# A change to a kernel

A Trainium2 kernel in raw Bass. Each change is traced through the code before it is run; then its result is given, and at the end why.

## The inputs

From the reference program:

~~~python
kernel_name = 'mk_flamingo_gated_d1_seqx_r8_53bad9'
~~~

The reference program's inputs, by name, type and shape:

~~~text
x: float32 [8, 128, 512]
ctx_4096: float32 [8, 128, 512]
mask_BxSxS2_bk0: bool [8, 128, 128]
g_xattn: float32 [1]
g_ffn: float32 [1]
L0_xattn_position_bias: float32 [32, 128, 128]
L0_xattn_ln_weight: float32 [512]
L0_xattn_w_q: float32 [4096, 512]
L0_xattn_w_k: float32 [4096, 512]
L0_xattn_w_v: float32 [4096, 512]
L0_xattn_w_out: float32 [512, 4096]
L0_ffn_lora_A: float32 [8, 16, 512]
L0_ffn_lora_B: float32 [8, 512, 16]
L0_ffn_W: float32 [512, 512]
L0_ffn_bias: float32 [512]
L0_ffn_lora_weights: float32 [8]
~~~

## The kernel

This version passes the check below.

~~~python
import concourse.bass as bass
from concourse import mybir
from contextlib import ExitStack
FP32 = mybir.dt.float32
FP32R = mybir.dt.float32r
U8 = mybir.dt.uint8
ALU = mybir.AluOpType
ACT = mybir.ActivationFunctionType
AX = mybir.AxisListType
B, S, D = 8, 128, 512
H, DH = 32, 128
P = 128
NC = D // P
HB = B // 2
HT = HB * S
PAIRS = H // 2
N_LORA, RANK = 8, 16
EPS = 1e-5
LORA_SCALE = 2.0
MASKED = 1e30
def gated_block(nc, x, ctx_t, mask, g_xattn, g_ffn, bias, ln_w, wq, wk, wv, wo,
                lora_a, lora_bt, w_t, ffn_bias, lora_w, out):
    stack = ExitStack()
    with stack:
        def sb(name, shape, dt=FP32):
            return stack.enter_context(nc.sbuf_tensor(name, shape, dt))
        def ps(name):
            return stack.enter_context(nc.psum_tensor(name, [P, 512], FP32))
        def sem(name):
            return stack.enter_context(nc.semaphore(name))
        x_tok = sb("x_tok", [P, B, D])
        acc = sb("acc", [P, B, D])
        xn_hi = sb("xn_hi", [P, NC, B * S], FP32R)
        xn_lo = sb("xn_lo", [P, NC, B * S], FP32R)
        cx_hi = sb("cx_hi", [P, NC, B * S], FP32R)
        cx_lo = sb("cx_lo", [P, NC, B * S], FP32R)
        wqk_stage = sb("wqk_stage", [P, 2, 2, D])
        wqk_hi = sb("wqk_hi", [P, 2, 2, D], FP32R)
        wqk_lo = sb("wqk_lo", [P, 2, 2, D], FP32R)
        wv_stage = sb("wv_stage", [P, NC, 2 * DH])
        wv_hi = sb("wv_hi", [P, NC, 2 * DH], FP32R)
        wv_lo = sb("wv_lo", [P, NC, 2 * DH], FP32R)
        wo_stage = sb("wo_stage", [P, 2, D])
        wo_hi = sb("wo_hi", [P, 2, D], FP32R)
        wo_lo = sb("wo_lo", [P, 2, D], FP32R)
        q_t = sb("q_t", [P, HT])
        k_t = sb("k_t", [P, HT])
        v_tok = sb("v_tok", [P, 2, HB, 2 * DH])
        at_hi = sb("at_hi", [P, 2, HT], FP32R)
        at_lo = sb("at_lo", [P, 2, HT], FP32R)
        scores = sb("scores", [P, HB, S])
        prob = sb("prob", [P, HB, S])
        prob_t = sb("prob_t", [P, HT])
        bias_stage = sb("bias_stage", [P, 2, S])
        bias_mask = sb("bias_mask", [P, 2, HB, S])
        mask_u8 = sb("mask_u8", [P, B, S], U8)
        mask_add = sb("mask_add", [P, B, S])
        row_used = sb("row_used", [P, B])
        row_best = sb("row_best", [P, B])
        neg_max_t = sb("neg_max_t", [P, HB])
        row_sum = sb("row_sum", [P, HB])
        row_inv = sb("row_inv", [P, HB])
        ident = sb("ident", [P, P])
        neg_half = sb("neg_half", [P, B])
        ln_w_b = sb("ln_w_b", [P, D])
        ffn_bias_b = sb("ffn_bias_b", [P, D])
        bn = sb("bn", [P, B, 6])
        mean_var = sb("mean_var", [P, B, 2])
        norm_v = sb("norm_v", [P, 6, B])
        gate_in = sb("gate_in", [P, 2])
        gate = sb("gate", [P, 2])
        lora_w_col = sb("lora_w_col", [P, 1])
        lora_a_sb = sb("lora_a_sb", [P, D])
        lora_b_sb = sb("lora_b_sb", [P, D])
        wf_hi = sb("wf_hi", [P, NC, D], FP32R)
        wf_lo = sb("wf_lo", [P, NC, D], FP32R)
        wf = wqk_stage[:, :, :, :].rearrange("p a b n -> p (a b) n")
        ve, rstd, neg_mean, rms_sq, rms_in, rms = (norm_v[:, i, :] for i in range(6))
        ps_s, ps_q, ps_k, ps_t, ps_pv, ps_z = (ps(n) for n in ("ps_s", "ps_q", "ps_k", "ps_t", "ps_pv", "ps_z"))
        ps_x = [ps("ps_x0"), ps("ps_x1")]
        ps_f = [ps_q, ps_k]
        x_in = [sem(f"x_in{t}") for t in range(B)]
        cx_first_in = [sem(f"cx_first_in{c}") for c in range(NC)]
        cx_second_in, first_k_in = sem("cx_second_in"), sem("first_k_in")
        wqk_in = [sem(f"wqk_in{j}") for j in range(2)]
        wv_in, wo_in, bias_in, mask_in = sem("wv_in"), sem("wo_in"), sem("bias_in"), sem("mask_in")
        gate_ld, ln_w_in, lora_in, wf_in = sem("gate_ld"), sem("ln_w_in"), sem("lora_in"), sem("wf_in")
        out_stored = sem("out_stored")
        cx_hi_done, cx_first_split, cx_second_split = sem("cx_hi_done"), sem("cx_first_split"), sem("cx_second_split")
        first_k_hi, first_k_split, first_v_rest = sem("first_k_hi"), sem("first_k_split"), sem("first_v_rest")
        wqk_hi_done = [sem(f"wqk_hi_done{j}") for j in range(2)]
        wqk_split = [sem(f"wqk_split{j}") for j in range(2)]
        wv_hi_done, wv_split, wo_hi_done, wo_split = (sem(n) for n in ("wv_hi_done", "wv_split", "wo_hi_done", "wo_split"))
        consts = sem("consts")
        stats_done, rstd_ready, y_done, xs_done = (sem(n) for n in ("stats_done", "rstd_ready", "y_done", "xs_done"))
        z_turned, z_hi_done, z_split = sem("z_turned"), sem("z_hi_done"), sem("z_split")
        pool_step, vec_step = sem("pool_step"), sem("vec_step")
        q_done, q_copied, k_done, k_copied = (sem(n) for n in ("q_done", "q_copied", "k_done", "k_copied"))
        s_done, bm_ready, s_biased, neg_max, exp_done, row_inv_done, row_scale, p_norm = (
            sem(n) for n in ("s_done", "bm_ready", "s_biased", "neg_max", "exp_done", "row_inv_done", "row_scale", "p_norm"))
        t_done, pt_copied, pv_done, at_hi_done, at_split = (sem(n) for n in ("t_done", "pt_copied", "pv_done", "at_hi_done", "at_split"))
        v_done, v_copied = sem("v_done"), sem("v_copied")
        o_done, o_added = sem("o_done"), sem("o_added")
        gate_ready, mask_ready, used_ready = sem("gate_ready"), sem("mask_ready"), sem("used_ready")
        lora_scaled, m_done, m_added, m_hi_done, m_split = (sem(n) for n in ("lora_scaled", "m_done", "m_added", "m_hi_done", "m_split"))
        bias_gated, x2_done, z_normed, x2_biased, f_done, f_out = (
            sem(n) for n in ("bias_gated", "x2_done", "z_normed", "x2_biased", "f_done", "f_out"))
        block = stack.enter_context(nc.Block())
        def as_f32(ap):
            return ap.bitcast(FP32)
        ctx_stage = [v_tok[:, :, :, :].rearrange("p s b n -> p (s b n)").rearrange("p (c n) -> p c n", c=NC),
                     acc[:, HB:B, :]]
        xs = [lora_a_sb, lora_b_sb]
        def turned(n):
            return ps_z if n % 2 == 0 else ps_x[1] if n < B else ps_s
        def tokens(t):
            return slice(t * S, (t + 1) * S)
        def half(s):
            return slice(s * HT, (s + 1) * HT)
        @block.sync
        def _(sp):
            def load_wqk(p, j):
                sp.dma_start(wqk_stage[:, j, 0, :], wq[2 * p + j]).then_inc(wqk_in[j], 16)
                sp.dma_start(wqk_stage[:, j, 1, :], wk[2 * p + j]).then_inc(wqk_in[j], 16)
            sp.dma_start(ctx_stage[0][:, 0, :], ctx_t[0, :, 0, :]).then_inc(cx_first_in[0], 16)
            sp.dma_start(wqk_stage[:, 0, 1, :], wk[0]).then_inc(first_k_in, 16)
            for c in range(1, NC):
                sp.dma_start(ctx_stage[0][:, c, :], ctx_t[0, :, c, :]).then_inc(cx_first_in[c], 16)
            sp.dma_start(wv_stage[:, :, :], wv[0]).then_inc(wv_in, 16)
            for t in range(HB):
                sp.dma_start(x_tok[:, t, :], x[t]).then_inc(x_in[t], 16)
            load_wqk(0, 1)
            sp.dma_start(ln_w_b[:, :], ln_w.partition_broadcast(P)).then_inc(ln_w_in, 16)
            sp.dma_start(wqk_stage[:, 0, 0, :], wq[0]).then_inc(wqk_in[0], 16)
            sp.dma_start(mask_u8[:, :, :], mask).then_inc(mask_in, 16)
            sp.dma_start(bias_stage[:, :, :], bias[0]).then_inc(bias_in, 16)
            sp.dma_start(ctx_stage[1], ctx_t[1]).then_inc(cx_second_in, 16)
            for t in range(HB, B):
                sp.dma_start(x_tok[:, t, :], x[t]).then_inc(x_in[t], 16)
            sp.dma_start(wo_stage[:, :, :], wo[0]).then_inc(wo_in, 16)
            sp.dma_start(gate_in[:, 0:1], g_xattn.partition_broadcast(P)).then_inc(gate_ld, 16)
            sp.dma_start(gate_in[:, 1:2], g_ffn.partition_broadcast(P)).then_inc(gate_ld, 16)
            sp.dma_start(ffn_bias_b[:, :], ffn_bias.partition_broadcast(P)).then_inc(gate_ld, 16)
            def prefetch(p):
                sp.wait_ge(wv_split, p + 1)
                sp.dma_start(wv_stage[:, :, :], wv[p + 1]).then_inc(wv_in, 16)
                for j in range(2):
                    sp.wait_ge(wqk_split[j], p + 1)
                    load_wqk(p + 1, j)
                sp.wait_ge(wo_split, p + 1)
                sp.dma_start(wo_stage[:, :, :], wo[p + 1]).then_inc(wo_in, 16)
                sp.wait_ge(bm_ready, 4 * p + 4)
                sp.dma_start(bias_stage[:, :, :], bias[p + 1]).then_inc(bias_in, 16)
            sp.wait_ge(first_v_rest, 1)
            prefetch(0)
            sp.wait_ge(z_turned, B)
            sp.dma_start(lora_a_sb[:, :], lora_a).then_inc(lora_in, 16)
            sp.dma_start(lora_b_sb[:, :], lora_bt).then_inc(lora_in, 16)
            sp.dma_start(lora_w_col[:, :], lora_w).then_inc(lora_in, 16)
            with sp.Fori(1, PAIRS - 1) as p:
                prefetch(p)
            for j in range(2):
                sp.wait_ge(wqk_split[j], PAIRS)
            sp.dma_start(wf, w_t).then_inc(wf_in, 16)
            for t in range(B):
                sp.wait_ge(f_out, t + 1)
                sp.dma_start(out[t], acc[:, t, :]).then_inc(out_stored, 16)
            sp.wait_ge(out_stored, 16 * B)
        @block.gpsimd
        def _(pool):
            step = [0]
            def link(ins):
                step[0] += 1
                ins.then_inc(pool_step, 1)
                pool.wait_ge(pool_step, step[0])
            g = nc.gpsimd
            link(g.memset(ident[:, :], 0.0))
            link(g.affine_select(out=ident[:, :], in_=ident[:, :], compare_op=ALU.not_equal, fill=1.0,
                                 base=0, pattern=[[-1, P]], channel_multiplier=1))
            g.memset(neg_half[:, :], -0.5).then_inc(consts, 1)
            pool.wait_ge(consts, 1)
            def norm_scales(s):
                h = slice(s * HB, (s + 1) * HB)
                pool.wait_ge(stats_done, (s + 1) * HB)
                mean, var = mean_var[:, h, 0], mean_var[:, h, 1]
                link(g.tensor_scalar(ve[:, h], var, EPS, None, ALU.add))
                link(g.tensor_tensor(out=rstd[:, h], in0=ve[:, h], in1=neg_half[:, h], op=ALU.pow))
                link(g.tensor_tensor(out=neg_mean[:, h], in0=mean, in1=rstd[:, h], op=ALU.mult))
                link(g.tensor_scalar(neg_mean[:, h], neg_mean[:, h], -1.0, None, ALU.mult))
                link(g.tensor_tensor(out=rms_sq[:, h], in0=var, in1=rstd[:, h], op=ALU.mult))
                link(g.tensor_tensor(out=rms_sq[:, h], in0=rms_sq[:, h], in1=rstd[:, h], op=ALU.mult))
                link(g.tensor_scalar(rms_in[:, h], rms_sq[:, h], EPS, None, ALU.add))
                g.tensor_tensor(out=rms[:, h], in0=rms_in[:, h], in1=neg_half[:, h], op=ALU.pow).then_inc(rstd_ready, 1)
            def bias_and_mask(p, k):
                s, j = k // 2, k % 2
                if k == 0:
                    pool.wait_ge(bias_in, 16 * (p + 1))
                if not (isinstance(p, int) and 4 * p + k < 2):
                    pool.wait_ge(s_biased, 4 * p + k - 1)
                g.tensor_tensor(out=bias_mask[:, j, :, :],
                                in0=bias_stage[:, j, :].unsqueeze(1).to_broadcast([P, HB, S]),
                                in1=mask_add[:, s * HB:(s + 1) * HB, :], op=ALU.add).then_inc(bm_ready, 1)
            pool.wait_ge(wv_hi_done, 1)
            g.tensor_tensor(out=wv_lo[:, NC // 2:, :], in0=wv_stage[:, NC // 2:, :],
                            in1=as_f32(wv_hi[:, NC // 2:, :]), op=ALU.subtract).then_inc(first_v_rest, 1)
            norm_scales(0)
            pool.wait_ge(mask_in, 16)
            g.tensor_scalar(mask_add[:, :, :], mask_u8[:, :, :], MASKED, -MASKED, ALU.mult, ALU.add).then_inc(mask_ready, 1)
            pool.wait_ge(mask_ready, 1)
            bias_and_mask(0, 0)
            for c in range(NC):
                pool.wait_ge(cx_hi_done, NC + c + 1)
                g.tensor_tensor(out=cx_lo[:, c, half(1)], in0=ctx_stage[1][:, c, :],
                                in1=as_f32(cx_hi[:, c, half(1)]), op=ALU.subtract).then_inc(cx_second_split, 1)
            norm_scales(1)
            for k in range(1, 4):
                bias_and_mask(0, k)
            with pool.Fori(1, PAIRS - 1) as p:
                for k in range(4):
                    bias_and_mask(p, k)
            pool.wait_ge(lora_in, 48)
            g.tensor_scalar(lora_b_sb[:, :], lora_b_sb[:, :], lora_w_col[:, 0:1], LORA_SCALE,
                            ALU.mult, ALU.mult).then_inc(lora_scaled, 1)
            pool.wait_ge(gate_ready, 1)
            g.tensor_scalar(ffn_bias_b[:, :], ffn_bias_b[:, :], gate[:, 1:2], 1.0,
                            ALU.mult, ALU.mult).then_inc(bias_gated, 1)
            pool.wait_ge(bias_gated, 1)
            for k in range(4):
                bias_and_mask(PAIRS - 1, k)
            def x2_scale(t):
                pool.wait_ge(x2_done, t + 1)
                link(g.tensor_scalar(ve[:, t:t + 1], mean_var[:, t, 1:2], EPS, None, ALU.add))
                link(g.tensor_tensor(out=rstd[:, t:t + 1], in0=ve[:, t:t + 1], in1=neg_half[:, 0:1], op=ALU.pow))
                g.tensor_scalar(neg_mean[:, t:t + 1], mean_var[:, t, 0:1], rstd[:, t:t + 1], -1.0,
                                ALU.mult, ALU.mult).then_inc(rstd_ready, 1)
            def x2_bias(t):
                pool.wait_ge(z_normed, t + 1)
                g.tensor_tensor(out=x_tok[:, t, :], in0=x_tok[:, t, :], in1=ffn_bias_b[:, :],
                                op=ALU.add).then_inc(x2_biased, 1)
            x2_scale(0)
            for t in range(1, B):
                x2_scale(t)
                x2_bias(t - 1)
            x2_bias(B - 1)
        @block.tensor
        def _(pe):
            def three(o, l_hi, l_lo, r_hi, r_lo, start, stop):
                nc.tensor.matmul(o, l_hi, r_hi, start=start, stop=False)
                nc.tensor.matmul(o, l_hi, r_lo, start=False, stop=False)
                return nc.tensor.matmul(o, l_lo, r_hi, start=False, stop=stop)
            def project(k, key, arriving=False):
                s, j = k // 2, k % 2
                o, r_hi, r_lo = (ps_k, cx_hi, cx_lo) if key else (ps_q, xn_hi, xn_lo)
                for c in range(NC):
                    if arriving:
                        pe.wait_ge(cx_first_split, c + 1)
                    w = slice(c * DH, (c + 1) * DH)
                    last = three(o[:, :], wqk_hi[:, j, int(key), w], wqk_lo[:, j, int(key), w],
                                 r_hi[:, c, half(s)], r_lo[:, c, half(s)], c == 0, c == NC - 1)
                last.then_inc(k_done if key else q_done, 1)
            def values(s):
                for i in range(2):
                    for b in (2 * i, 2 * i + 1):
                        o = ps_x[i][:, (b % 2) * 2 * DH:(b % 2 + 1) * 2 * DH]
                        for c in range(NC):
                            last = three(o, cx_hi[:, c, tokens(s * HB + b)], cx_lo[:, c, tokens(s * HB + b)],
                                         wv_hi[:, c, :], wv_lo[:, c, :], c == 0, c == NC - 1)
                    last.then_inc(v_done, 1)
            def turn(src, n, ready):
                pe.wait_ge(ready, n % B + 1)
                if n >= 2:
                    pe.wait_ge(z_split, n - 1)
                else:
                    pe.wait_ge(v_copied, 2)
                for c in range(NC):
                    last = nc.tensor.transpose(turned(n)[:, c * P:(c + 1) * P], src[:, c * P:(c + 1) * P], ident[:, :])
                last.then_inc(z_turned, 1)
            def out_tile(p, k, b):
                first = 8 * p - 4 + 2 * k
                if b == 0:
                    pe.wait_ge(wo_split, p + (k > 0))
                    pe.wait_ge(at_split, 4 * p + k)
                if b < 2 and k < 4:
                    pe.wait_ge(v_copied, 4 * p + k + 2)
                else:
                    pe.wait_ge(o_added, first + b - 1)
                for j in range(2):
                    last = three(ps_x[b % 2][:, :], at_hi[:, j, tokens(b)], at_lo[:, j, tokens(b)],
                                 wo_hi[:, j, :], wo_lo[:, j, :], j == 0, j == 1)
                last.then_inc(o_done, 1)
            def score(p, k):
                u = 4 * p + k
                pe.wait_ge(q_copied, u + 1)
                pe.wait_ge(k_copied, u + 1)
                if not (isinstance(u, int) and u == 0):
                    pe.wait_ge(s_biased, u)
                for b in range(HB):
                    last = nc.tensor.matmul(ps_s[:, tokens(b)], q_t[:, tokens(b)], k_t[:, tokens(b)], start=True, stop=True)
                last.then_inc(s_done, 1)
            def turn_probs(p, k):
                u = 4 * p + k
                pe.wait_ge(p_norm, u + 1)
                for b in range(HB):
                    last = nc.tensor.transpose(ps_t[:, tokens(b)], prob[:, b, :], ident[:, :])
                last.then_inc(t_done, 1)
            def attend(p, k):
                u, s, j = 4 * p + k, k // 2, k % 2
                pe.wait_ge(pt_copied, u + 1)
                if j == 0:
                    pe.wait_ge(v_copied, 4 * p + 2 * s + 2)
                if not (isinstance(u, int) and u == 0):
                    pe.wait_ge(at_split, u)
                for b in range(HB):
                    last = nc.tensor.matmul(ps_pv[:, tokens(b)], v_tok[:, s, b, j * DH:(j + 1) * DH],
                                            prob_t[:, tokens(b)], start=True, stop=True)
                last.then_inc(pv_done, 1)
            def unit(p, k, first=False, last=False):
                score(p, k)
                if not (last and k == 3):
                    nk = (k + 1) % 4
                    pe.wait_ge(wqk_split[nk % 2], p + 1 + (k == 3))
                    if first and k == 1:
                        pe.wait_ge(z_split, B)
                        pe.wait_ge(cx_second_split, NC)
                    project(nk, False)
                    if not (first and k == 0):
                        project(nk, True)
                if first and k == 0:
                    turn(xs[0], HB, xs_done)
                if last and k < 2:
                    merge(2 * k)
                turn_probs(p, k)
                if last and k < 2:
                    merge(2 * k + 1)
                if k % 2 == 0:
                    if not (first and k == 0):
                        for b in range(HB):
                            out_tile(p, k, b)
                elif not (last and k == 3):
                    pe.wait_ge(wv_split, p + 1 + (k == 3))
                    if not (first and k == 1):
                        pe.wait_ge(o_added, 8 * p + 2 * (k - 1))
                    values((k // 2 + 1) % 2)
                attend(p, k)
            def merge(c):
                if c == 0:
                    pe.wait_ge(lora_scaled, 1)
                else:
                    pe.wait_ge(m_added, c)
                nc.tensor.matmul(ps_z[:, :], lora_a_sb[:, c * P:(c + 1) * P], lora_b_sb[:, :],
                                 start=True, stop=True).then_inc(m_done, 1)
            def ffn(t):
                pe.wait_ge(z_split, B + t + 1)
                if t == 0:
                    pe.wait_ge(m_split, NC)
                if t >= 2:
                    pe.wait_ge(f_out, t - 1)
                for c in range(NC):
                    last = three(ps_f[t % 2][:, :], xn_hi[:, c, tokens(t)], xn_lo[:, c, tokens(t)],
                                 wf_hi[:, c, :], wf_lo[:, c, :], c == 0, c == NC - 1)
                last.then_inc(f_done, 1)
            pe.wait_ge(first_k_split, 1)
            project(0, True, arriving=True)
            pe.wait_ge(wv_split, 1)
            pe.wait_ge(first_v_rest, 1)
            values(0)
            pe.wait_ge(consts, 1)
            turn(xs[0], 0, xs_done)
            turn(xs[1], 1, xs_done)
            pe.wait_ge(wqk_split[1], 1)
            pe.wait_ge(k_copied, 1)
            project(1, True)
            turn(xs[0], 2, xs_done)
            turn(xs[1], 3, xs_done)
            pe.wait_ge(wqk_split[0], 1)
            pe.wait_ge(z_split, HB)
            project(0, False)
            unit(0, 0, first=True)
            for t in range(HB + 1, B):
                turn(xs[t % 2], t, xs_done)
            for k in range(1, 4):
                unit(0, k, first=True)
            with pe.Fori(1, PAIRS - 1) as p:
                for k in range(4):
                    unit(p, k)
            p = PAIRS - 1
            for k in range(2):
                unit(p, k, last=True)
            def turn_z(t):
                turn(acc[:, t, :], B + t, z_normed)
            score(p, 2)
            project(3, False)
            project(3, True)
            turn_probs(p, 2)
            score(p, 3)
            for b in range(HB):
                out_tile(p, 2, b)
            attend(p, 2)
            turn_probs(p, 3)
            turn_z(0)
            attend(p, 3)
            turn_z(1)
            ffn(0)
            for b in range(HB):
                out_tile(p, 4, b)
            for t in range(2, B):
                turn_z(t)
                ffn(t - 1)
            ffn(B - 1)
        @block.scalar
        def _(act):
            a = nc.scalar
            def z_hi(n):
                act.wait_ge(z_turned, n + 1)
                a.copy(xn_hi[:, :, tokens(n % B)], turned(n)[:, :].rearrange("p (c n) -> p c n", c=NC)).then_inc(z_hi_done, 1)
            def copy_q(u):
                act.wait_ge(q_done, u + 1)
                if not (isinstance(u, int) and u == 0):
                    act.wait_ge(s_done, u)
                a.copy(q_t[:, :], ps_q[:, :]).then_inc(q_copied, 1)
            def copy_k(u):
                act.wait_ge(k_done, u + 1)
                if not (isinstance(u, int) and u == 0):
                    act.wait_ge(s_done, u)
                a.copy(k_t[:, :], ps_k[:, :]).then_inc(k_copied, 1)
            def copy_v(blocks, s):
                for i in range(2):
                    act.wait_ge(v_done, 2 * blocks + i + 1)
                    a.copy(v_tok[:, s, 2 * i:2 * i + 2, :].rearrange("p b n -> p (b n)"), ps_x[i][:, :]).then_inc(v_copied, 1)
            def attended_hi(u, j):
                act.wait_ge(pv_done, u + 1)
                a.copy(at_hi[:, j, :], ps_pv[:, :]).then_inc(at_hi_done, 1)
            def exps(u):
                act.wait_ge(neg_max, u + 1)
                if not (isinstance(u, int) and u == 0):
                    act.wait_ge(t_done, u)
                for b in range(HB):
                    last = a.activation(prob[:, b, :], scores[:, b, :], ACT.Exp, bias=neg_max_t[:, b:b + 1],
                                        scale=1.0, accum_out=row_sum[:, b:b + 1])
                last.then_inc(exp_done, 1)
            def copy_pt(u):
                act.wait_ge(t_done, u + 1)
                if not (isinstance(u, int) and u == 0):
                    act.wait_ge(pv_done, u)
                a.copy(prob_t[:, :], ps_t[:, :]).then_inc(pt_copied, 1)
            def hi_wqk(n, j, used):
                act.wait_ge(wqk_in[j], 32 * n - 16 * (j == 0))
                if used is not None:
                    act.wait_ge(k_done, used)
                a.copy(wqk_hi[:, j, :, :], wqk_stage[:, j, :, :]).then_inc(wqk_hi_done[j], 1)
            def hi_wv(n, used):
                act.wait_ge(wv_in, 16 * n)
                if used is not None:
                    act.wait_ge(v_done, used)
                a.copy(wv_hi[:, :, :], wv_stage[:, :, :]).then_inc(wv_hi_done, 1)
            def hi_wo(n, used):
                act.wait_ge(wo_in, 16 * n)
                if used is not None:
                    act.wait_ge(o_done, used)
                a.copy(wo_hi[:, :, :], wo_stage[:, :, :]).then_inc(wo_hi_done, 1)
            def hi_cx(s, c):
                act.wait_ge(cx_second_in if s else cx_first_in[c], 16)
                a.copy(cx_hi[:, c, half(s)], ctx_stage[s][:, c, :]).then_inc(cx_hi_done, 1)
            def layer_norm(t):
                a.activation(acc[:, t, :], x_tok[:, t, :], ACT.Identity, bias=neg_mean[:, t:t + 1],
                             scale=rstd[:, t:t + 1]).then_inc(y_done, 1)
            def weights_hi(p, k, first):
                if k == 1:
                    hi_wo(p + 1, None if first else 8 * p)
                if k == 2:
                    hi_wqk(p + 2, 0, 4 * p + 3)
                    hi_wv(p + 2, 4 * p + 4)
                if k == 3:
                    hi_wqk(p + 2, 1, 4 * p + 4)
            def unit(p, k, first=False, last=False):
                u = 4 * p + k
                if not (first and k == 0):
                    attended_hi(u - 1, (k + 1) % 2)
                exps(u)
                if not (last and k > 1):
                    weights_hi(p, k, first)
                if not (last and k == 3):
                    copy_q(u + 1)
                    copy_k(u + 1)
                if last and k < 2:
                    merged_hi(2 * k)
                copy_pt(u)
                if last and k < 2:
                    merged_hi(2 * k + 1)
                if k % 2 == 1 and not (last and k == 3):
                    copy_v(2 * p + (k + 1) // 2, (k // 2 + 1) % 2)
            def merged_hi(c):
                act.wait_ge(m_added, c + 1)
                a.copy(wf_hi[:, c, :], wf[:, c, :]).then_inc(m_hi_done, 1)
            hi_cx(0, 0)
            act.wait_ge(first_k_in, 16)
            a.copy(wqk_hi[:, 0, 1, :], wqk_stage[:, 0, 1, :]).then_inc(first_k_hi, 1)
            for c in range(1, NC):
                hi_cx(0, c)
            hi_wv(1, None)
            copy_k(0)
            hi_wqk(1, 1, None)
            act.wait_ge(rstd_ready, 1)
            layer_norm(0)
            layer_norm(1)
            layer_norm(2)
            layer_norm(3)
            act.wait_ge(wqk_in[0], 16)
            a.copy(wqk_hi[:, 0, 0, :], wqk_stage[:, 0, 0, :]).then_inc(wqk_hi_done[0], 1)
            copy_v(0, 0)
            for t in range(HB):
                z_hi(t)
            for c in range(NC):
                hi_cx(1, c)
            copy_q(0)
            act.wait_ge(rstd_ready, 2)
            for t in range(HB, B):
                act.wait_ge(cx_second_split, t - HB + 1)
                layer_norm(t)
            act.wait_ge(gate_ld, 48)
            a.activation(gate[:, :], gate_in[:, :], ACT.Tanh).then_inc(gate_ready, 1)
            unit(0, 0, first=True)
            for t in range(HB, B):
                z_hi(t)
            for k in range(1, 4):
                unit(0, k, first=True)
            with act.Fori(1, PAIRS - 1) as p:
                for k in range(4):
                    unit(p, k)
            p = PAIRS - 1
            for k in range(2):
                unit(p, k, last=True)
            def norm_z(t):
                act.wait_ge(rstd_ready, 2 + t + 1)
                a.activation(acc[:, t, :], x_tok[:, t, :], ACT.Identity, bias=neg_mean[:, t:t + 1],
                             scale=rstd[:, t:t + 1]).then_inc(z_normed, 1)
            u = 4 * p + 2
            attended_hi(u - 1, 1)
            exps(u)
            copy_q(u + 1)
            copy_k(u + 1)
            copy_pt(u)
            exps(u + 1)
            norm_z(0)
            attended_hi(u, 0)
            copy_pt(u + 1)
            z_hi(B)
            norm_z(1)
            attended_hi(u + 1, 1)
            z_hi(B + 1)
            for t in range(2, 6):
                norm_z(t)
            z_hi(B + 2)
            norm_z(6)
            z_hi(B + 3)
            norm_z(7)
            for t in range(4, B):
                z_hi(B + t)
        @block.vector
        def _(dve):
            v = nc.vector
            step = [0]
            def link(ins):
                step[0] += 1
                ins.then_inc(vec_step, 1)
                dve.wait_ge(vec_step, step[0])
            def stats(t):
                link(v.bn_stats(bn[:, t, :], x_tok[:, t, :]))
                return v.bn_aggr(mean_var[:, t, :], bn[:, t, :])
            def z_lo(n):
                dve.wait_ge(z_hi_done, n + 1)
                o = xn_lo[:, :, tokens(n % B)]
                v.tensor_tensor(o, turned(n)[:, :].rearrange("p (c n) -> p c n", c=NC),
                                as_f32(xn_hi[:, :, tokens(n % B)]), ALU.subtract).then_inc(z_split, 1)
            def scale_x(t):
                dve.wait_ge(y_done, t + 1)
                if t == 0:
                    dve.wait_ge(ln_w_in, 16)
                if t >= 2:
                    dve.wait_ge(z_turned, t - 1)
                v.scalar_tensor_tensor(out=xs[t % 2][:, :], in0=acc[:, t, :], scalar=rms[:, t:t + 1],
                                       in1=ln_w_b[:, :], op0=ALU.mult, op1=ALU.mult).then_inc(xs_done, 1)
            def lo(hi_done, n, out_lo, whole, hi, done):
                dve.wait_ge(hi_done, n)
                v.tensor_tensor(out_lo, whole, as_f32(hi), ALU.subtract).then_inc(done, 1)
            def lo_wqk(n, j):
                lo(wqk_hi_done[j], n, wqk_lo[:, j, :, :], wqk_stage[:, j, :, :], wqk_hi[:, j, :, :], wqk_split[j])
            def lo_wv(n):
                lo(wv_hi_done, n, wv_lo[:, :, :], wv_stage[:, :, :], wv_hi[:, :, :], wv_split)
            def lo_wo(n):
                lo(wo_hi_done, n, wo_lo[:, :, :], wo_stage[:, :, :], wo_hi[:, :, :], wo_split)
            def attended_lo(u, j):
                lo(at_hi_done, u + 1, at_lo[:, j, :], ps_pv[:, :], at_hi[:, j, :], at_split)
            def softmax_in(u, j):
                dve.wait_ge(s_done, u + 1)
                dve.wait_ge(bm_ready, u + 1)
                if not (isinstance(u, int) and u == 0):
                    dve.wait_ge(exp_done, u)
                v.tensor_tensor(scores[:, :, :], ps_s[:, :].rearrange("p (b n) -> p b n", b=HB),
                                bias_mask[:, j, :, :], ALU.add).then_inc(s_biased, 1)
                dve.wait_ge(s_biased, u + 1)
                v.tensor_reduce(neg_max_t[:, :], scores[:, :, :], AX.X, ALU.max, negate=True).then_inc(neg_max, 1)
            def softmax_out(u, s):
                dve.wait_ge(exp_done, u + 1)
                v.reciprocal(row_inv[:, :], row_sum[:, :]).then_inc(row_inv_done, 1)
                dve.wait_ge(row_inv_done, u + 1)
                v.tensor_tensor(row_inv[:, :], row_inv[:, :], row_used[:, s * HB:(s + 1) * HB], ALU.mult).then_inc(row_scale, 1)
                dve.wait_ge(row_scale, u + 1)
                v.tensor_tensor(prob[:, :, :], prob[:, :, :],
                                row_inv[:, :].unsqueeze(2).to_broadcast([P, HB, S]), ALU.mult).then_inc(p_norm, 1)
            def add_out(done, s, b):
                dve.wait_ge(o_done, done + 1)
                t = s * HB + b
                v.tensor_tensor(acc[:, t, :], ps_x[b % 2][:, :], acc[:, t, :], ALU.add).then_inc(o_added, 1)
            def unit(p, k, first=False, last=False):
                u, s, j = 4 * p + k, k // 2, k % 2
                softmax_in(u, j)
                if first and k == 0:
                    scale_x(4)
                else:
                    attended_lo(u - 1, 1 - j)
                softmax_out(u, s)
                if k == 1:
                    lo_wo(p + 1)
                if k == 2 and not last:
                    lo_wqk(p + 2, 0)
                    lo_wv(p + 2)
                if k == 3 and not last:
                    lo_wqk(p + 2, 1)
                if last and k < 2:
                    merged(2 * k)
                    merged(2 * k + 1)
                if j == 0 and not (first and k == 0):
                    for b in range(HB):
                        add_out(8 * p - 4 + 2 * k + b, 1 - s, b)
            def merged(c):
                if c == 0:
                    dve.wait_ge(wf_in, 16)
                dve.wait_ge(m_done, c + 1)
                v.tensor_tensor(wf[:, c, :], ps_z[:, :], wf[:, c, :], ALU.add).then_inc(m_added, 1)
                lo(m_hi_done, c + 1, wf_lo[:, c, :], wf[:, c, :], wf_hi[:, c, :], m_split)
            def lo_cx(c):
                lo(cx_hi_done, c + 1, cx_lo[:, c, half(0)], ctx_stage[0][:, c, :], cx_hi[:, c, half(0)], cx_first_split)
            lo_cx(0)
            lo(first_k_hi, 1, wqk_lo[:, 0, 1, :], wqk_stage[:, 0, 1, :], wqk_hi[:, 0, 1, :], first_k_split)
            for c in range(1, NC):
                lo_cx(c)
            lo(wv_hi_done, 1, wv_lo[:, :NC // 2, :], wv_stage[:, :NC // 2, :], wv_hi[:, :NC // 2, :], wv_split)
            for t in range(HB):
                dve.wait_ge(x_in[t], 16)
                stats(t).then_inc(stats_done, 1)
            lo_wqk(1, 1)
            scale_x(0)
            scale_x(1)
            lo(wqk_hi_done[0], 1, wqk_lo[:, 0, 0, :], wqk_stage[:, 0, 0, :], wqk_hi[:, 0, 0, :], wqk_split[0])
            z_lo(0)
            scale_x(2)
            z_lo(1)
            scale_x(3)
            z_lo(2)
            z_lo(3)
            for t in range(HB, B):
                dve.wait_ge(x_in[t], 16)
                stats(t).then_inc(stats_done, 1)
            dve.wait_ge(mask_ready, 1)
            link(v.tensor_reduce(row_best[:, :], mask_add[:, :, :], AX.X, ALU.max))
            v.tensor_scalar(row_used[:, :], row_best[:, :], -0.5 * MASKED, None, ALU.is_ge).then_inc(used_ready, 1)
            dve.wait_ge(used_ready, 1)
            unit(0, 0, first=True)
            scale_x(5)
            z_lo(4)
            scale_x(6)
            z_lo(5)
            scale_x(7)
            z_lo(6)
            z_lo(7)
            for k in range(1, 4):
                unit(0, k, first=True)
            with dve.Fori(1, PAIRS - 1) as p:
                for k in range(4):
                    unit(p, k)
            p = PAIRS - 1
            for k in range(2):
                unit(p, k, last=True)
            def gate_x(t):
                dve.wait_ge(o_added, 8 * PAIRS - 8 + t + 1)
                link(v.scalar_tensor_tensor(out=x_tok[:, t, :], in0=acc[:, t, :], scalar=gate[:, 0:1],
                                            in1=x_tok[:, t, :], op0=ALU.mult, op1=ALU.add))
                stats(t).then_inc(x2_done, 1)
            def result(t):
                dve.wait_ge(f_done, t + 1)
                dve.wait_ge(x2_biased, t + 1)
                v.scalar_tensor_tensor(out=acc[:, t, :], in0=ps_f[t % 2][:, :], scalar=gate[:, 1:2],
                                       in1=x_tok[:, t, :], op0=ALU.mult, op1=ALU.add).then_inc(f_out, 1)
            def last_out(b):
                add_out(8 * PAIRS - 4 + b, 1, b)
            def first_out(b):
                add_out(8 * PAIRS - 8 + b, 0, b)
            u = 4 * p + 2
            softmax_in(u, 0)
            attended_lo(u - 1, 1)
            softmax_out(u, 1)
            softmax_in(u + 1, 1)
            first_out(0)
            gate_x(0)
            softmax_out(u + 1, 1)
            first_out(1)
            first_out(2)
            gate_x(1)
            first_out(3)
            attended_lo(u, 0)
            gate_x(2)
            z_lo(B)
            attended_lo(u + 1, 1)
            z_lo(B + 1)
            gate_x(3)
            result(0)
            last_out(0)
            gate_x(4)
            last_out(1)
            gate_x(5)
            last_out(2)
            last_out(3)
            z_lo(B + 2)
            gate_x(6)
            result(1)
            z_lo(B + 3)
            gate_x(7)
            result(2)
            for t in range(4, B):
                z_lo(B + t)
                result(t - 1)
            result(B - 1)
def kernel(x, ctx_4096, mask_BxSxS2_bk0, g_xattn, g_ffn, L0_xattn_position_bias, L0_xattn_ln_weight,
           L0_xattn_w_q, L0_xattn_w_k, L0_xattn_w_v, L0_xattn_w_out, L0_ffn_lora_A, L0_ffn_lora_B,
           L0_ffn_W, L0_ffn_bias, L0_ffn_lora_weights):
    import numpy as np
    import concourse.bacc as bacc
    from concourse.bass_utils import run_bass_kernel_spmd
    def laid(a, shape, axes, to):
        return np.ascontiguousarray(np.asarray(a).reshape(shape).transpose(axes).reshape(to))
    arrays = {
        "x": np.ascontiguousarray(x),
        "ctx_t": laid(ctx_4096, (2, HT, NC, P), (0, 3, 2, 1), (2, P, NC, HT)),
        "mask": np.ascontiguousarray(np.asarray(mask_BxSxS2_bk0).transpose(1, 0, 2)),
        "g_xattn": np.ascontiguousarray(g_xattn),
        "g_ffn": np.ascontiguousarray(g_ffn),
        "bias": laid(L0_xattn_position_bias, (PAIRS, 2, S, S), (0, 2, 1, 3), (PAIRS, S, 2, S)),
        "ln_w": np.ascontiguousarray(L0_xattn_ln_weight),
        "wq": laid(L0_xattn_w_q, (H, DH, NC, P), (0, 3, 2, 1), (H, P, NC * DH)),
        "wk": laid(L0_xattn_w_k, (H, DH, NC, P), (0, 3, 2, 1), (H, P, NC * DH)),
        "wv": laid(L0_xattn_w_v, (PAIRS, 2 * DH, NC, P), (0, 3, 2, 1), (PAIRS, P, NC, 2 * DH)),
        "wo": laid(L0_xattn_w_out, (D, PAIRS, 2, DH), (1, 3, 2, 0), (PAIRS, DH, 2, D)),
        "lora_a": laid(L0_ffn_lora_A, (N_LORA * RANK, D), (0, 1), (N_LORA * RANK, D)),
        "lora_bt": laid(L0_ffn_lora_B, (N_LORA, D, RANK), (0, 2, 1), (N_LORA * RANK, D)),
        "w_t": laid(L0_ffn_W, (D, NC, P), (2, 1, 0), (P, NC, D)),
        "ffn_bias": np.ascontiguousarray(L0_ffn_bias),
        "lora_w": np.repeat(np.asarray(L0_ffn_lora_weights), RANK).reshape(P, 1),
    }
    nc = bacc.Bacc("TRN2", target_bir_lowering=False, num_devices=1)
    args = [nc.dram_tensor(f"{name}_dram", a.shape, mybir.dt.from_np(a.dtype), kind="ExternalInput").ap()
            for name, a in arrays.items()]
    out = nc.dram_tensor("out_dram", (B, S, D), FP32, kind="ExternalOutput").ap()
    gated_block(nc, *args, out)
    r = run_bass_kernel_spmd(nc, [{f"{name}_dram": a for name, a in arrays.items()}], core_ids=[0])
    return r.results[0]["out_dram"]
~~~

## The check

Each version is built for the chip and then run in the instruction-level simulator with its race detector on. The run must end, and the outputs must be finite and agree with the reference within bounds. A version can fail by a data race, a semaphore race, a deadlock, NaN or inf, wrong values, a read of memory that it has not written, or a refusal by the build. The simulator fills memory that was never written with NaN and refuses most reads of bytes that still belong to an earlier tile.

## Change 1, to the kernel above

~~~diff
--- before.py
+++ after.py
@@ -61,12 +61,14 @@
         row_sum = sb("row_sum", [P, HB])
         row_inv = sb("row_inv", [P, HB])
         ident = sb("ident", [P, P])
-        neg_half = sb("neg_half", [P, B])
+        neg_half = sb("neg_half", [P, 2, HB])
         ln_w_b = sb("ln_w_b", [P, D])
         ffn_bias_b = sb("ffn_bias_b", [P, D])
         bn = sb("bn", [P, B, 6])
         mean_var = sb("mean_var", [P, B, 2])
-        norm_v = sb("norm_v", [P, 6, B])
+        norm_in = sb("norm_in", [P, 2, B])
+        norm_out = sb("norm_out", [P, 2, B])
+        norm_v = sb("norm_v", [P, 2, B])
         gate_in = sb("gate_in", [P, 2])
         gate = sb("gate", [P, 2])
         lora_w_col = sb("lora_w_col", [P, 1])
@@ -75,7 +77,8 @@
         wf_hi = sb("wf_hi", [P, NC, D], FP32R)
         wf_lo = sb("wf_lo", [P, NC, D], FP32R)
         wf = wqk_stage[:, :, :, :].rearrange("p a b n -> p (a b) n")
-        ve, rstd, neg_mean, rms_sq, rms_in, rms = (norm_v[:, i, :] for i in range(6))
+        ve, rms_in, rstd, rms = norm_in[:, 0, :], norm_in[:, 1, :], norm_out[:, 0, :], norm_out[:, 1, :]
+        ve_inv, neg_mean = norm_v[:, 0, :], norm_v[:, 1, :]
         ps_s, ps_q, ps_k, ps_t, ps_pv, ps_z = (ps(n) for n in ("ps_s", "ps_q", "ps_k", "ps_t", "ps_pv", "ps_z"))
         ps_x = [ps("ps_x0"), ps("ps_x1")]
         ps_f = [ps_q, ps_k]
@@ -92,7 +95,8 @@
         wqk_split = [sem(f"wqk_split{j}") for j in range(2)]
         wv_hi_done, wv_split, wo_hi_done, wo_split = (sem(n) for n in ("wv_hi_done", "wv_split", "wo_hi_done", "wo_split"))
         consts = sem("consts")
-        stats_done, rstd_ready, y_done, xs_done = (sem(n) for n in ("stats_done", "rstd_ready", "y_done", "xs_done"))
+        norm_in_ready, norm_out_ready = sem("norm_in_ready"), sem("norm_out_ready")
+        rstd_ready, y_done, xs_done = (sem(n) for n in ("rstd_ready", "y_done", "xs_done"))
         z_turned, z_hi_done, z_split = sem("z_turned"), sem("z_hi_done"), sem("z_split")
         pool_step, vec_step = sem("pool_step"), sem("vec_step")
         q_done, q_copied, k_done, k_copied = (sem(n) for n in ("q_done", "q_copied", "k_done", "k_copied"))
@@ -103,6 +107,7 @@
         o_done, o_added = sem("o_done"), sem("o_added")
         gate_ready, mask_ready, used_ready = sem("gate_ready"), sem("mask_ready"), sem("used_ready")
         lora_scaled, m_done, m_added, m_hi_done, m_split = (sem(n) for n in ("lora_scaled", "m_done", "m_added", "m_hi_done", "m_split"))
+        x_gated = sem("x_gated")
         bias_gated, x2_done, z_normed, x2_biased, f_done, f_out = (
             sem(n) for n in ("bias_gated", "x2_done", "z_normed", "x2_biased", "f_done", "f_out"))
         block = stack.enter_context(nc.Block())
@@ -132,11 +137,11 @@
             load_wqk(0, 1)
             sp.dma_start(ln_w_b[:, :], ln_w.partition_broadcast(P)).then_inc(ln_w_in, 16)
             sp.dma_start(wqk_stage[:, 0, 0, :], wq[0]).then_inc(wqk_in[0], 16)
+            for t in range(HB, B):
+                sp.dma_start(x_tok[:, t, :], x[t]).then_inc(x_in[t], 16)
             sp.dma_start(mask_u8[:, :, :], mask).then_inc(mask_in, 16)
             sp.dma_start(bias_stage[:, :, :], bias[0]).then_inc(bias_in, 16)
             sp.dma_start(ctx_stage[1], ctx_t[1]).then_inc(cx_second_in, 16)
-            for t in range(HB, B):
-                sp.dma_start(x_tok[:, t, :], x[t]).then_inc(x_in[t], 16)
             sp.dma_start(wo_stage[:, :, :], wo[0]).then_inc(wo_in, 16)
             sp.dma_start(gate_in[:, 0:1], g_xattn.partition_broadcast(P)).then_inc(gate_ld, 16)
             sp.dma_start(gate_in[:, 1:2], g_ffn.partition_broadcast(P)).then_inc(gate_ld, 16)
@@ -177,20 +182,13 @@
             link(g.memset(ident[:, :], 0.0))
             link(g.affine_select(out=ident[:, :], in_=ident[:, :], compare_op=ALU.not_equal, fill=1.0,
                                  base=0, pattern=[[-1, P]], channel_multiplier=1))
-            g.memset(neg_half[:, :], -0.5).then_inc(consts, 1)
+            g.memset(neg_half[:, :, :], -0.5).then_inc(consts, 1)
             pool.wait_ge(consts, 1)
             def norm_scales(s):
                 h = slice(s * HB, (s + 1) * HB)
-                pool.wait_ge(stats_done, (s + 1) * HB)
-                mean, var = mean_var[:, h, 0], mean_var[:, h, 1]
-                link(g.tensor_scalar(ve[:, h], var, EPS, None, ALU.add))
-                link(g.tensor_tensor(out=rstd[:, h], in0=ve[:, h], in1=neg_half[:, h], op=ALU.pow))
-                link(g.tensor_tensor(out=neg_mean[:, h], in0=mean, in1=rstd[:, h], op=ALU.mult))
-                link(g.tensor_scalar(neg_mean[:, h], neg_mean[:, h], -1.0, None, ALU.mult))
-                link(g.tensor_tensor(out=rms_sq[:, h], in0=var, in1=rstd[:, h], op=ALU.mult))
-                link(g.tensor_tensor(out=rms_sq[:, h], in0=rms_sq[:, h], in1=rstd[:, h], op=ALU.mult))
-                link(g.tensor_scalar(rms_in[:, h], rms_sq[:, h], EPS, None, ALU.add))
-                g.tensor_tensor(out=rms[:, h], in0=rms_in[:, h], in1=neg_half[:, h], op=ALU.pow).then_inc(rstd_ready, 1)
+                pool.wait_ge(norm_in_ready, s + 1)
+                g.tensor_tensor(out=norm_out[:, :, h], in0=norm_in[:, :, h], in1=neg_half[:, :, :],
+                                op=ALU.pow).then_inc(norm_out_ready, 1)
             def bias_and_mask(p, k):
                 s, j = k // 2, k % 2
                 if k == 0:
@@ -204,6 +202,7 @@
             g.tensor_tensor(out=wv_lo[:, NC // 2:, :], in0=wv_stage[:, NC // 2:, :],
                             in1=as_f32(wv_hi[:, NC // 2:, :]), op=ALU.subtract).then_inc(first_v_rest, 1)
             norm_scales(0)
+            norm_scales(1)
             pool.wait_ge(mask_in, 16)
             g.tensor_scalar(mask_add[:, :, :], mask_u8[:, :, :], MASKED, -MASKED, ALU.mult, ALU.add).then_inc(mask_ready, 1)
             pool.wait_ge(mask_ready, 1)
@@ -212,7 +211,6 @@
                 pool.wait_ge(cx_hi_done, NC + c + 1)
                 g.tensor_tensor(out=cx_lo[:, c, half(1)], in0=ctx_stage[1][:, c, :],
                                 in1=as_f32(cx_hi[:, c, half(1)]), op=ALU.subtract).then_inc(cx_second_split, 1)
-            norm_scales(1)
             for k in range(1, 4):
                 bias_and_mask(0, k)
             with pool.Fori(1, PAIRS - 1) as p:
@@ -230,7 +228,7 @@
             def x2_scale(t):
                 pool.wait_ge(x2_done, t + 1)
                 link(g.tensor_scalar(ve[:, t:t + 1], mean_var[:, t, 1:2], EPS, None, ALU.add))
-                link(g.tensor_tensor(out=rstd[:, t:t + 1], in0=ve[:, t:t + 1], in1=neg_half[:, 0:1], op=ALU.pow))
+                link(g.tensor_tensor(out=rstd[:, t:t + 1], in0=ve[:, t:t + 1], in1=neg_half[:, 0, 0:1], op=ALU.pow))
                 g.tensor_scalar(neg_mean[:, t:t + 1], mean_var[:, t, 0:1], rstd[:, t:t + 1], -1.0,
                                 ALU.mult, ALU.mult).then_inc(rstd_ready, 1)
             def x2_bias(t):
@@ -364,14 +362,12 @@
             pe.wait_ge(wv_split, 1)
             pe.wait_ge(first_v_rest, 1)
             values(0)
-            pe.wait_ge(consts, 1)
-            turn(xs[0], 0, xs_done)
-            turn(xs[1], 1, xs_done)
             pe.wait_ge(wqk_split[1], 1)
             pe.wait_ge(k_copied, 1)
             project(1, True)
-            turn(xs[0], 2, xs_done)
-            turn(xs[1], 3, xs_done)
+            pe.wait_ge(consts, 1)
+            for t in range(HB):
+                turn(xs[t % 2], t, xs_done)
             pe.wait_ge(wqk_split[0], 1)
             pe.wait_ge(z_split, HB)
             project(0, False)
@@ -508,18 +504,22 @@
             act.wait_ge(wqk_in[0], 16)
             a.copy(wqk_hi[:, 0, 0, :], wqk_stage[:, 0, 0, :]).then_inc(wqk_hi_done[0], 1)
             copy_v(0, 0)
+            hi_cx(1, 0)
+            hi_cx(1, 1)
             for t in range(HB):
                 z_hi(t)
-            for c in range(NC):
-                hi_cx(1, c)
+            hi_cx(1, 2)
+            hi_cx(1, 3)
             copy_q(0)
-            act.wait_ge(rstd_ready, 2)
-            for t in range(HB, B):
-                act.wait_ge(cx_second_split, t - HB + 1)
-                layer_norm(t)
+            def second_norms():
+                act.wait_ge(rstd_ready, 2)
+                for t in range(HB, B):
+                    act.wait_ge(cx_second_split, t - HB + 1)
+                    layer_norm(t)
+            second_norms()
+            unit(0, 0, first=True)
             act.wait_ge(gate_ld, 48)
             a.activation(gate[:, :], gate_in[:, :], ACT.Tanh).then_inc(gate_ready, 1)
-            unit(0, 0, first=True)
             for t in range(HB, B):
                 z_hi(t)
             for k in range(1, 4):
@@ -630,9 +630,17 @@
                 if last and k < 2:
                     merged(2 * k)
                     merged(2 * k + 1)
+                    for t in range(k * HB, (k + 1) * HB):
+                        gate_x(t)
                 if j == 0 and not (first and k == 0):
                     for b in range(HB):
                         add_out(8 * p - 4 + 2 * k + b, 1 - s, b)
+            def gate_x(t):
+                if t == 0:
+                    dve.wait_ge(gate_ready, 1)
+                dve.wait_ge(o_added, 8 * PAIRS - 12 + (t // HB + 1) * HB)
+                v.scalar_tensor_tensor(out=x_tok[:, t, :], in0=acc[:, t, :], scalar=gate[:, 0:1],
+                                       in1=x_tok[:, t, :], op0=ALU.mult, op1=ALU.add).then_inc(x_gated, 1)
             def merged(c):
                 if c == 0:
                     dve.wait_ge(wf_in, 16)
@@ -641,15 +649,30 @@
                 lo(m_hi_done, c + 1, wf_lo[:, c, :], wf[:, c, :], wf_hi[:, c, :], m_split)
             def lo_cx(c):
                 lo(cx_hi_done, c + 1, cx_lo[:, c, half(0)], ctx_stage[0][:, c, :], cx_hi[:, c, half(0)], cx_first_split)
+            def half_stats(s):
+                h = slice(s * HB, (s + 1) * HB)
+                for t in range(s * HB, (s + 1) * HB):
+                    dve.wait_ge(x_in[t], 16)
+                    link(stats(t))
+                link(v.tensor_scalar(ve[:, h], mean_var[:, h, 1], EPS, None, ALU.add))
+                link(v.reciprocal(ve_inv[:, h], ve[:, h]))
+                link(v.tensor_tensor(ve_inv[:, h], ve_inv[:, h], mean_var[:, h, 1], ALU.mult))
+                v.tensor_scalar(rms_in[:, h], ve_inv[:, h], EPS, None, ALU.add).then_inc(norm_in_ready, 1)
+            def neg_means(s):
+                h = slice(s * HB, (s + 1) * HB)
+                dve.wait_ge(norm_out_ready, s + 1)
+                v.scalar_tensor_tensor(out=neg_mean[:, h], in0=mean_var[:, h, 0], scalar=-1.0,
+                                       in1=rstd[:, h], op0=ALU.mult, op1=ALU.mult).then_inc(rstd_ready, 1)
             lo_cx(0)
             lo(first_k_hi, 1, wqk_lo[:, 0, 1, :], wqk_stage[:, 0, 1, :], wqk_hi[:, 0, 1, :], first_k_split)
             for c in range(1, NC):
                 lo_cx(c)
             lo(wv_hi_done, 1, wv_lo[:, :NC // 2, :], wv_stage[:, :NC // 2, :], wv_hi[:, :NC // 2, :], wv_split)
-            for t in range(HB):
-                dve.wait_ge(x_in[t], 16)
-                stats(t).then_inc(stats_done, 1)
+            half_stats(0)
+            neg_means(0)
             lo_wqk(1, 1)
+            half_stats(1)
+            neg_means(1)
             scale_x(0)
             scale_x(1)
             lo(wqk_hi_done[0], 1, wqk_lo[:, 0, 0, :], wqk_stage[:, 0, 0, :], wqk_hi[:, 0, 0, :], wqk_split[0])
@@ -659,9 +682,6 @@
             scale_x(3)
             z_lo(2)
             z_lo(3)
-            for t in range(HB, B):
-                dve.wait_ge(x_in[t], 16)
-                stats(t).then_inc(stats_done, 1)
             dve.wait_ge(mask_ready, 1)
             link(v.tensor_reduce(row_best[:, :], mask_add[:, :, :], AX.X, ALU.max))
             v.tensor_scalar(row_used[:, :], row_best[:, :], -0.5 * MASKED, None, ALU.is_ge).then_inc(used_ready, 1)
@@ -682,50 +702,40 @@
             p = PAIRS - 1
             for k in range(2):
                 unit(p, k, last=True)
-            def gate_x(t):
+            def gate_out(t):
+                dve.wait_ge(x_gated, t + 1)
+                dve.wait_ge(o_done, 8 * PAIRS - 8 + t + 1)
+                v.scalar_tensor_tensor(out=x_tok[:, t, :], in0=ps_x[t % 2][:, :], scalar=gate[:, 0:1],
+                                       in1=x_tok[:, t, :], op0=ALU.mult, op1=ALU.add).then_inc(o_added, 1)
                 dve.wait_ge(o_added, 8 * PAIRS - 8 + t + 1)
-                link(v.scalar_tensor_tensor(out=x_tok[:, t, :], in0=acc[:, t, :], scalar=gate[:, 0:1],
-                                            in1=x_tok[:, t, :], op0=ALU.mult, op1=ALU.add))
                 stats(t).then_inc(x2_done, 1)
             def result(t):
                 dve.wait_ge(f_done, t + 1)
                 dve.wait_ge(x2_biased, t + 1)
                 v.scalar_tensor_tensor(out=acc[:, t, :], in0=ps_f[t % 2][:, :], scalar=gate[:, 1:2],
                                        in1=x_tok[:, t, :], op0=ALU.mult, op1=ALU.add).then_inc(f_out, 1)
-            def last_out(b):
-                add_out(8 * PAIRS - 4 + b, 1, b)
-            def first_out(b):
-                add_out(8 * PAIRS - 8 + b, 0, b)
             u = 4 * p + 2
             softmax_in(u, 0)
             attended_lo(u - 1, 1)
             softmax_out(u, 1)
             softmax_in(u + 1, 1)
-            first_out(0)
-            gate_x(0)
+            gate_out(0)
             softmax_out(u + 1, 1)
-            first_out(1)
-            first_out(2)
-            gate_x(1)
-            first_out(3)
+            gate_out(1)
+            gate_out(2)
+            gate_out(3)
             attended_lo(u, 0)
-            gate_x(2)
             z_lo(B)
             attended_lo(u + 1, 1)
             z_lo(B + 1)
-            gate_x(3)
             result(0)
-            last_out(0)
-            gate_x(4)
-            last_out(1)
-            gate_x(5)
-            last_out(2)
-            last_out(3)
+            gate_out(4)
+            gate_out(5)
+            gate_out(6)
+            gate_out(7)
             z_lo(B + 2)
-            gate_x(6)
             result(1)
             z_lo(B + 3)
-            gate_x(7)
             result(2)
             for t in range(4, B):
                 z_lo(B + t)
~~~

### Trace

1. The diff in order.
   - `neg_half` becomes [P,2,HB]. `norm_in`, `norm_out` and a smaller `norm_v` replace the six-row `norm_v`. `rms_sq` goes, `ve_inv` comes.
   - `stats_done` goes; `norm_in_ready`, `norm_out_ready` and `x_gated` come.
   - SP: the loads of x 4..7 move ahead of mask, bias and the second context.
   - Pool: `norm_scales` shrinks to one `pow`, both halves run before the mask, and `x2_scale` indexes `neg_half[:, 0, 0:1]`.
   - PE: turns 0 and 1 move behind `project(1, True)`.
   - ACT: two `hi_cx(1, c)` move before `z_hi(0..3)`, and the tanh gate moves behind `unit(0, 0)`.
   - DVE: `half_stats` and `neg_means` come. `gate_x` moves into the last `unit` calls for k = 0, 1. `gate_out` replaces `first_out`, `last_out` and the old `gate_x`.

2. Shapes of the new norm operands. `norm_out[:, :, h]`, `norm_in[:, :, h]` and `neg_half[:, :, :]` are all [P,2,4], in SBUF, on Pool. `mean_var[:, h, 1]` is [P,4] with step 2, against `ve[:, h]` of [P,4]. The Trainium skill's PSUM page bars GpSimd from PSUM; nothing here lies there. Growth is tens of bytes per partition.

3. Values: does the rewrite keep the scales? `ve` = var+EPS, `ve_inv` = var/(var+EPS), and `rms_in` adds EPS. The old `rms_sq` was var·rstd², which is the same. `norm_out` row 0 is `ve^-0.5` = `rstd`, row 1 is `rms`. `neg_means` gives -mean·rstd. The formulas agree.

4. Who writes before the reads? `ve` and `ve_inv` are chained by `link`, each with its own wait. `rms_in` carries `norm_in_ready`, and Pool waits for `s + 1`. `neg_means` waits `norm_out_ready` before reading `rstd`. ACT waits `rstd_ready`, which DVE increments after that wait, so ACT is ordered behind Pool too. `scale_x` reads `rms` on DVE, behind the same wait. Writers precede readers under every new name.

5. Can the start of the kernel stall? DVE `half_stats(1)` needs `x_in[4..7]`, loaded with no SP wait before them. `neg_means(1)` needs Pool's second `pow`, which needs only `norm_in_ready` 2. Pool reaches it after `wv_hi_done` 1. PE's `project(1, True)` needs `wqk_split[1]` 1, from DVE's `lo_wqk(1, 1)` after `neg_means(0)`, and `k_copied` 1, from ACT's `copy_k(0)` before any layer norm. Turns 0 and 1 need `v_copied` 2 and `xs_done` 1, 2; ACT's `copy_v(0, 0)` follows `values(0)`. Turn 2 needs `z_split` 1; ACT's `z_hi(0)` now stands behind `hi_cx(1, 0)` and `hi_cx(1, 1)`, which need only a DMA. No cycle forms.

6. Is the second context overwritten early in `acc[:, HB:B, :]`? `second_norms` still waits `cx_second_split` t-HB+1 before writing `acc[:, t, :]`, and chunk c of the stage is `acc[:, HB+c]`. Pool increments that semaphore after reading chunk c. Ordered.

7. Two engines now increment `rstd_ready`: DVE in `neg_means` and Pool in `x2_scale`. Pool's first follows `x2_done` 1, a DVE event after both `neg_means`, and ACT's wait for 2 lies far upstream of it. Ordered.

8. The gate moved behind `unit(0, 0)` on ACT. Pool's `gate_ready` wait comes after its main loop. `gate_x(0)` waits `gate_ready` on DVE for the first use there. Closed.

9. Now the new `gate_x` wait: `dve.wait_ge(o_added, 8 * PAIRS - 12 + (t // HB + 1) * HB)`. PAIRS is 16, so it is 128-12+4 = 120 for t = 0..3 and 124 for t = 4..7. Is 120 reached when k = 0 of the last pair gets there?

10. Count `o_added`. `add_out` increments once per call, with calls only when `j == 0` and not the very first unit. Unit (0,2) uses done indices 8·0-4+4 = 0..3, count 4. Unit (1,0) uses 4..7, count 8. A middle trip, (7,2), uses 56..59, count 60. Unit (14,2) uses 112..115, count 116. Unit (15,0) uses 116..119, count 120. The code's own constant agrees: `gate_out(0)` increments and then waits 8·16-8+1 = 121, so 120 are expected before it.

11. Order on DVE inside `unit(15, 0, last=True)`: `softmax_in`, `attended_lo`, `softmax_out`, `merged(0)`, `merged(1)`, then `for t in range(k * HB, (k + 1) * HB): gate_x(t)`, and only afterwards `if j == 0 ...: add_out(...)`. At `gate_x(0)` the count is 116, and the wait asks for 120. The four increments that would give 117..120 are in the `add_out` calls behind this wait in the same DVE stream.

12. Could another engine supply them? `.then_inc(o_added, 1)` occurs in `add_out` and in `gate_out`, both DVE. PE and ACT only wait on it or ignore it. So the DVE stream waits on its own later instructions. For k = 1 the wait of 124 against 120 would be unmet as well, since counts 121..124 come only from `gate_out(0..3)`, later on DVE.

13. Do the others stop? PE's `out_tile(15, 0, b)` for b ≥ 2 waits `first + b - 1` with first = 116, so 117 for b = 2. That increment also sits behind the DVE wait. SP waits for `f_out`, which never comes. The whole kernel halts.

14. The rest, briefly. `gate_out` reads one PSUM tensor (`ps_x`) with an SBUF tensor and a scalar column, within the one-PSUM-input limit for VectorE in the skill's PSUM page. It waits `x_gated` t+1 before rereading `x_tok`, and `o_done` 121+t before reading the bank. Algebraically gate·(acc+o)+x is split soundly.

15. Weighing: the norm rewrite, the reordering and the gate move close. The `gate_x` threshold does not: 120 is demanded when only 116 can exist, on every schedule, with the missing four increments behind it on the same queue. Nothing earlier was found to fail. The forecast is a hang in the last pair's first unit.

Verdict before the run: it deadlocks (chance of passing: 2 in 100).

### Result

The version deadlocked.

~~~text
DeadlockException: Deadlock detected!
simulate(): machine quiescent with 50 timeline(s) still parked — deadlock:
  core 0 I-1161: parked on SemWait { wait: SyncWait { sync_type: semaphore, id: 170, ant_name: Some("o_added"), wait_mode: sem_ge_imm, wait_value: Some(117), wait_reg: None }, receive_overhead_ns: 29 }
  core 0 I-143: parked on SemWait { wait: SyncWait { sync_type: semaphore, id: 185, ant_name: Some("f_out"), wait_mode: sem_ge_imm, wait_value: Some(1), wait_reg: None }, receive_overhead_ns: 0 }
  core 0 I-1868: parked on SemWait { wait: SyncWait { sync_type: semaphore, id: 164, ant_name: Some("pv_done"), wait_mode: sem_ge_imm, wait_value: Some(61), wait_reg: None }, receive_overhead_ns: 8 }
  core 0 I-2288: parked on SemWait { wait: SyncWait { sync_type: semaphore, id: 170, ant_name: So
~~~

## Trying a fix

Steps 9 to 13 found it: the parked `o_added` 117 is PE's third `out_tile(15, 0, b)`, and `f_out` 1 is SP. `pv_done` 61 is ACT's `attended_hi(60, 0)`. Each `gate_x` needs its half's pair-14 sums, so 116 and 120, not 120 and 124.

~~~diff
--- before.py
+++ after.py
@@ -639,5 +639,5 @@
                 if t == 0:
                     dve.wait_ge(gate_ready, 1)
-                dve.wait_ge(o_added, 8 * PAIRS - 12 + (t // HB + 1) * HB)
+                dve.wait_ge(o_added, 8 * PAIRS - 16 + (t // HB + 1) * HB)
                 v.scalar_tensor_tensor(out=x_tok[:, t, :], in0=acc[:, t, :], scalar=gate[:, 0:1],
                                        in1=x_tok[:, t, :], op0=ALU.mult, op1=ALU.add).then_inc(x_gated, 1)
~~~

`gate_x(0..3)` now waits for 116, reached in unit (14,2), which last writes `acc` 0..3. `gate_x(4..7)` waits for 120, reached in unit (15,0), before k = 1. Both waits still cover the latest write of the tiles they read. The tail counts stay 121 to 128. The remaining risk is a fault hidden behind the halt, in `gate_out` or the reordered tail; tracing those waits found no cycle. Chance of passing: 91 in 100.

The patched version passed the check.

The pass confirms that 116 and 120 are enough and that no further fault stood behind the halt under the check; the patched version was not run on a chip. The patch cures the fault and gives up nothing: both waits still cover the `add_out` that wrote the tile. Moving the loop behind `add_out` instead would leave k = 1 asking for 124.

## Why change 1 failed

When an engine waits for a count that it alone raises, increments in front of the wait in its own stream must reach that count. The rule comes from the code: DVE alone increments `o_added`. Before the change each `gate_x(t)` stood behind the `first_out` or `last_out` call that brought its count. The Trainium skill calls the VectorE queue strict FIFO, so a chip would hang too (not run).

The trace in hindsight. The forecast was right, and by the real cause. Steps 9 to 12 decided it.

Step 2 holds a false sentence, harmless here: "Growth is tens of bytes per partition". The old `norm_v` is 6·8·4 = 192 bytes; `norm_in`, `norm_out` and the new `norm_v` are 64 each, 192 together, and `neg_half` stays 32. The declared shapes grow by 0.

The patched version keeps the norm rewrite, the reordered loads and the moved gate, and it passed. Step 12's second stall, at k = 1, never got its turn; the same line removes it.

To carry over. When a semaphore wait is moved, count the increments that precede it in program order, those of earlier loop trips included. If the waiting engine makes all the increments itself, those that come after the wait in program order cannot help meet it.
